# A change to a kernel

A Trainium2 kernel in Tile for eight cores. Each change is traced through the code before it is run; then its result is given, and at the end why.

## The inputs

From the reference program:

~~~python
kernel_name = 'mk_adj_resnorm_d1_adj_r2_11efc2'
_drawn_inputs = setup_float32
def setup_float32(seed: int=0):
    np.random.seed(seed)
    _w = jnp.asarray
    def _rec_inputs():
        import jax
        import jax.numpy as jnp
        _gk = jax.random.key(0)
        x = -0.0005207 + 1.001 * jax.random.normal(jax.random.fold_in(_gk, 1), (4096, 256), jnp.float32)
        _w = (1.0 + jnp.arange(4096, dtype=jnp.float32)) ** (-0.5)
        _w = _w / _w.mean()
        _pij = jnp.clip(0.00195312 * _w[:, None] * _w[None, :], 0.0, 1.0)
        _a = jax.random.uniform(jax.random.fold_in(_gk, 2), (4096, 4096)) < _pij
        _af = _a.astype(jnp.float32)
        adj = _af
        return (x, adj)
    x, adj = _rec_inputs()
    def _L0_gnn_setup():
        import jax, jax.numpy as jnp
        import numpy as np
        N = 2048
        INPUT_DIM = 256
        KEY_DIM = 64
        OUT_DIM = 256
        N_HEADS = 8
        def _xavier_normal(key, shape, gain):
            fan_in, fan_out = (shape[-2], shape[-1])
            std = gain * (2.0 / (fan_in + fan_out)) ** 0.5
            return jax.random.normal(key, shape, dtype=jnp.float32) * std
        key = jax.random.key(0)
        kx, ka, kk, kq, kv, ko = jax.random.split(key, 6)
        gain = 2.0 ** 0.5
        node_matrix = jax.random.normal(kx, (N, INPUT_DIM), dtype=jnp.float32)
        adjacency_matrix = jax.random.randint(ka, (N, N), 0, 2).astype(jnp.float32)
        Wks = _xavier_normal(kk, (N_HEADS, INPUT_DIM, KEY_DIM), gain)
        Wqs = _xavier_normal(kq, (N_HEADS, INPUT_DIM, KEY_DIM), gain)
        Wvs = _xavier_normal(kv, (N_HEADS, INPUT_DIM, KEY_DIM), gain)
        Wo = _xavier_normal(ko, (N_HEADS, KEY_DIM, OUT_DIM), gain)
        return {'node_matrix': node_matrix, 'adjacency_matrix': adjacency_matrix, 'Wks': Wks, 'Wqs': Wqs, 'Wvs': Wvs, 'Wo': Wo}
    _L0_gnn_all = _L0_gnn_setup()
    _L0_gnn_in = {k: v for k, v in _L0_gnn_all.items() if k in ('Wks', 'Wqs', 'Wvs', 'Wo')}
    del _L0_gnn_all
    return {'x': x, 'adj': adj, 'L0_gnn_Wks': _L0_gnn_in['Wks'], 'L0_gnn_Wqs': _L0_gnn_in['Wqs'], 'L0_gnn_Wvs': _L0_gnn_in['Wvs'], 'L0_gnn_Wo': _L0_gnn_in['Wo']}
def setup_float32(seed=0):
    import zlib
    import numpy as np
    out = dict(_drawn_inputs(seed))
    spreads = {}
    factors = {}
    for name, (base, spread) in spreads.items():
        noise = np.random.default_rng([zlib.crc32(name.encode()), seed]).standard_normal(out[name].shape)
        drawn = base * np.exp(spread * noise) if base else spread * noise
        out[name] = jnp.asarray(drawn.astype(out[name].dtype))
    for name, factor in factors.items():
        out[name] = (out[name] * factor).astype(out[name].dtype)
    return out
def setup_inputs():
    return {k: jnp.asarray(v).astype(jnp.bfloat16) for k, v in setup_float32(0).items()}
~~~

## The kernel

This version passes the check below. Parts that the changes do not touch are left out, as marked.

~~~python
import ml_dtypes
import numpy as np
import concourse.bass as bass
from concourse import mybir
dt = mybir.dt
ALU = mybir.AluOpType
ACTF = mybir.ActivationFunctionType
AX = mybir.AxisListType
BF, F32, I32, U32 = dt.bfloat16, dt.float32, dt.int32, dt.uint32
BIG = 1.0e16
BLOCKS = ((0, 512, 48), (512, 1024, 40), (1536, 1024, 32), (2560, 1024, 24), (3584, 512, 16))
NCAND = sum(b[2] for b in BLOCKS)
# ... lines 13 to 26 left out
def constants():
# ... lines 28 to 30 left out
    perm = np.zeros((128, 4, 512), np.float32)
    perm[n % 128, n // 128, 16 * g + k] = 1
    ind = np.zeros((128, 4, 32), np.float32)
    ind[n % 128, n // 128, g] = 2.0 ** (k + 8)
    p = np.arange(128)
    sel = np.zeros((128, 4, 2, 8, 16), np.float32)
    for t in range(4):
        for lq in range(8):
            for kk in range(16):
                sel[p % 32 == 8 * t + lq, t, kk // 8, lq, kk] = 1
    msk = np.zeros((128, 4, 32), np.float32)
    msk[p, p // 32, :] = 1
    rep = np.zeros((128, 8, 8, 16), np.float32)
    for h in range(8):
        rep[p, p // 16, h, p % 16] = -BIG
    ident = np.eye(128, dtype=np.float32)
    bits = np.zeros((128, NCAND + 5), np.int32)
    o = 0
    for start, _, cap in BLOCKS:
        bits[:, o : o + cap] = 0x40000000 | start // 512
        o += cap
    bits[:, :NCAND] |= (p // 32 << 3)[:, None]
    bits[:, NCAND] = 1 << (p % 8)
    q = 16 * g + k
    bits[q % 128, NCAND + 1 + q // 128] = n
    iota = np.arange(256, dtype=np.float32)[None, :].astype(bf)
    first = np.concatenate([ind.reshape(128, -1), ident], 1).astype(bf)
    rest = np.concatenate([a.reshape(128, -1) for a in (perm, sel, msk, rep)], 1).astype(bf)
    return first, rest, np.ascontiguousarray(bits), iota
def kernel(tc, ins, outs):
    nc = tc.nc
    x, adj = ins["x"], ins["adj"]
    wk, wq, wv, wo = (ins["L0_gnn_" + n] for n in ("Wks", "Wqs", "Wvs", "Wo"))
    out = outs[0]
    pid = nc.partition_id()
    c_first, c_rest, c_bits, c_iota = constants()
    d_first = nc.inline_tensor(c_first, name="c_first")
    d_rest = nc.inline_tensor(c_rest, name="c_rest")
    d_bits = nc.inline_tensor(c_bits, name="c_bits")
    d_iota = nc.inline_tensor(c_iota, name="c_iota")
    adj_n = adj[:, :].rearrange("(u p r) m -> r p u m", u=4, r=8)
    x_n = x[:, :].rearrange("(u p r) d -> r p u d", u=4, r=8)
    out_n = out[:, :].rearrange("(n r) d -> n (r d)", r=8)
    with tc.sbuf_pool(name="per", bufs=1) as per:
        first = per.tile([128, 256], BF, name="first")
        rest = per.tile([128, c_rest.shape[1]], BF, name="rest")
        bits = per.tile([128, NCAND + 5], I32, name="bits")
        iota = per.tile([128, 256], BF, name="iota")
        ones = per.tile([128, 32], BF, name="ones")
        eps = per.tile([128, 1], F32, name="eps")
        A = [per.tile([128, 4, cols], BF, name=f"A{b}") for b, (_, cols, _) in enumerate(BLOCKS)]
        xn = per.tile([128, 4, 256], BF, name="xn")
        xq = per.tile([128, 4, 256], BF, name="xq")
        GT = per.tile([128, 2, 32, 128], BF, name="GT")
        YT = per.tile([128, 2, 8, 512], BF, name="YT")
        wq_s = per.tile([128, 2, 8, 64], BF, name="wq_s")
        wk_s = per.tile([128, 2, 8, 64], BF, name="wk_s")
        wv_s = per.tile([128, 2, 8, 64], BF, name="wv_s")
        wo_s = per.tile([128, 4, 256], BF, name="wo_s")
        nc.vector.memset(ones[:], 1.0)
        nc.vector.memset(iota[:], 0.0)
        nc.vector.memset(eps[:], 1e-5)
        nc.scalar.dma_start(out=first[:], in_=d_first[:, :])
        nc.scalar.preload_act_table_set("natural_log_exp_and_others")
        nc.scalar.dma_start(out=iota[0:1, :], in_=d_iota[:, :])
        for b, (start, cols, _) in enumerate(BLOCKS):
            nc.sync.dma_start(out=A[b][:], in_=adj_n[bass.ds(pid, 1), :, :, start : start + cols])
            if b == 1:
                nc.sync.dma_start(out=bits[:], in_=d_bits[:, :])
        nc.sync.dma_start(out=xn[:], in_=x_n[bass.ds(pid, 1), :, :, :])
        nc.sync.dma_start(out=rest[:, 0:2048], in_=d_rest[:, 0:2048])
        for w, ws in ((wq, wq_s), (wk, wk_s)):
            for c in range(2):
                nc.sync.dma_start(out=ws[:, c, :, :], in_=w[:, c * 128 : (c + 1) * 128, :].rearrange("h d k -> d h k"))
        nc.sync.dma_start(out=rest[:, 2048:], in_=d_rest[:, 2048:])
        for c in range(2):
            nc.sync.dma_start(out=wv_s[:, c, :, :], in_=wv[:, c * 128 : (c + 1) * 128, :].rearrange("h d k -> d h k"))
        nc.sync.dma_start(out=wo_s[:], in_=wo[:, :, :].rearrange("(a b) k o -> (b k) a o", b=2))
        ind = first[:, 0:128].rearrange("p (u l) -> p u l", u=4)
        ident = first[:, 128:256]
        perm = rest[:, 0:2048].rearrange("p (u q) -> p u q", u=4)
        sel = rest[:, 2048:3072].rearrange("p (t h f) -> p t h f", t=4, h=2)
        msk = rest[:, 3072:3200].rearrange("p (s r) -> p s r", s=4)
        rep = rest[:, 3200:4224].rearrange("p (l f) -> p l f", l=8)
        bit = bits[:, NCAND : NCAND + 1]
# ... lines 116 to 162 stand in the diff
    idxS = fs.tile([128, 16], U32, name="idxS")
    B4 = fs.tile([128, 4, 192], BF, name="B4")
    B0 = fs.tile([128, 512], BF, name="B0")
    cand = fs.tile([128, NCAND], F32, name="cand")
    ki = fs.tile([128, NCAND], I32, name="ki")
# ... lines 168 to 175 stand in the diff
                v = A[b][:, u, lo - start : hi - start].rearrange("p (n r) -> p n r", r=8)[:, :, bass.ds(pid, 1)]
                d = slice((lo - 1024 * u) // 8, (hi - 1024 * u) // 8)
                if b == 0:
                    nc.vector.tensor_tensor(out=v, in0=v, in1=ident[:, d].unsqueeze(2), op=ALU.max)
# ... lines 180 to 185 stand in the diff
        io = iota.rearrange("p (e a) -> p e a", e=8)[:, :, 0 : n // 8]
        for s in range(4):
            nc.tensor.matmul(pw[32 * s : 32 * s + 32, 0:n], lhsT=ones, rhs=io, start=True, stop=False, tile_position=(0, 32 * s))
            for u in range(4):
                nc.tensor.matmul(pw[32 * s : 32 * s + 32, 0:n], lhsT=ind[:, u, :], rhs=av[:, u, s, :, :], start=False, stop=u == 3, tile_position=(0, 32 * s))
        key = fs.tile([128, 256], F32, name="key", bufs=2)
        src = pw
        for r in range(cap // 8):
            m8 = cand[:, o + 8 * r : o + 8 * r + 8]
            nc.vector.max(out=m8, in_=src[:, 0:n])
            if r < cap // 8 - 1:
# ... lines 197 to 203 stand in the diff
    sp = fs.tile([32, 64], I32, name="sp")
    k2f, srtf, spf = k2[:].bitcast(F32), srt[:].bitcast(F32), sp[:].bitcast(F32)
    def merge(lo, hi):
        for r in range(lo, hi):
            nc.vector.max(out=srtf[:, 8 * r : 8 * r + 8], in_=k2f)
            if r < 15:
                nc.vector.match_replace(out=k2f, in_to_replace=srtf[:, 8 * r : 8 * r + 8], in_values=k2f, imm_value=0.0)
    merge(0, 4)
    nodes(nc, fs, srt[:, 0:32], 128, 32, "m", idxM[:, 0:1, :])
    merge(4, 9)
    c3 = fs.tile([32, 4, 40], F32, name="c3")
    for s in range(4):
        (nc.scalar.copy if s % 2 else nc.vector.tensor_copy)(c3[:, s, :], srtf[32 * s : 32 * s + 32, 32:72])
    c3v = c3[:].rearrange("p s r -> p (s r)")
    for q in range(8):
        nc.vector.max(out=spf[:, 8 * q : 8 * q + 8], in_=c3v)
        if q < 7:
            nc.vector.match_replace(out=c3v, in_to_replace=spf[:, 8 * q : 8 * q + 8], in_values=c3v, imm_value=0.0)
    st = fs.tile([32, 2, 32], U32, name="st")
    nodes(nc, fs, sp[:], 32, 64, "s", st[:])
    stv = st[:].rearrange("p a (x y) -> p a x y", y=2)
# ... lines 225 to 231 stand in the diff
        return t
    pairs = [4, 5, 6, 7, 0, 1, 2, 3, 8, 9, 10, 11, 12, 13, 14, 15]
    members = {pr: [2 * pr, 2 * pr + 1] if pr else [1] for pr in pairs}
    xm, xs = {}, {}
    def main_rows(prs):
        for pr in prs:
            for l in members[pr]:
                xm[l] = gather(idxM[:, 0, l : l + 1], "xm", 31)
# ... lines 240 to 253 stand in the diff
    xqT = fs.tile([128, 2, 512], BF, name="xqT")
    QT = fs.tile([128, 4, 512], BF, name="QT")
    for c in range(2):
        pt = pp.tile([128, 4, 128], BF, name="pt2", tag="b")
        for a in range(4):
            nc.tensor.transpose(pt[:, a, :], wk_s[:, c, 2 * a : 2 * a + 2, :].rearrange("p a b -> p (a b)"), ident)
        nc.scalar.copy(wkT[:, :, c, :], pt[:])
    for t in (1, 0, 2, 3):
        ts = slice(128 * t, 128 * t + 128)
        pt = pp.tile([128, 256], F32, name="pxq", tag="b")
        for u in range(4):
            nc.tensor.matmul(pt[:], lhsT=perm[:, u, ts], rhs=xn[:, u, :], start=u == 0, stop=u == 3)
        nc.scalar.copy(xq[:, t, :], pt[:])
        pt = pp.tile([128, 2, 128], BF, name="pxt", tag="b")
        for c in range(2):
            nc.tensor.transpose(pt[:, c, :], xq[:, t, 128 * c : 128 * c + 128], ident)
        nc.scalar.copy(xqT[:, :, ts], pt[:])
        pq = pp.tile([128, 4, 128], F32, name="pq", tag="b")
        for a in range(4):
            for c in range(2):
                nc.tensor.matmul(pq[:, a, :], lhsT=wq_s[:, c, 2 * a : 2 * a + 2, :].rearrange("p a b -> p (a b)"), rhs=xqT[:, c, ts], start=c == 0, stop=c == 1)
        nc.scalar.mul(QT[:, :, ts], pq[:], 0.125)
        for c in range(2):
            for par in range(2):
                pg = pp.tile([128, 4, 128], F32, name="pg", tag="d")
                for i in range(4):
# ... lines 280 to 346 stand in the diff
        o = 0
        for b, (_, _, cap) in enumerate(BLOCKS):
            o += cap
            nc.vector.tensor_scalar(ovf[:, b : b + 1], cand[:, o - 1 : o], 256.0, None, ALU.is_ge)
        lim = float(np.array([0x40000000 | 1 << 13], np.int32).view(np.float32)[0])
        nc.vector.tensor_scalar(ovf[:, 5:6], srtf[:, 127:128], lim, None, ALU.is_ge)
        nc.vector.tensor_scalar(ovf[:, 6:7], srtf[:, SEG : SEG + 1], lim, None, ALU.is_ge)
        nc.vector.memset(ovf[:, 7:8], 0.0)
        nc.vector.tensor_scalar(ovf[0:32, 7:8], spf[:, 63:64], lim, None, ALU.is_ge)
        for s in range(4):
            nc.vector.memset(ovf[32 * s : 32 * s + 1, 6:8], 0.0)
# ... lines 358 to 423 stand in the diff
    t2 = pool.tile([p, n], I32, name="t2" + tag)
    t3 = pool.tile([p, n], I32, name="t3" + tag)
    nc.vector.tensor_scalar(t1[:], keys, 7, 9, ALU.bitwise_and, ALU.logical_shift_left)
    nc.vector.tensor_scalar(t2[:], keys, 10, 7, ALU.logical_shift_right, ALU.bitwise_and)
    nc.vector.scalar_tensor_tensor(t3[:], keys, 0x3F8, t2[:], ALU.bitwise_and, ALU.bitwise_or)
    nc.vector.tensor_tensor(out=t1[:], in0=t1[:], in1=t3[:], op=ALU.add)
    nc.vector.transpose(out=dst.rearrange("p a l -> p (a l)"), in_=t1[:].bitcast(U32))
def spread(nc, pool, keys, p, n, sel, msk, dst, tag, ts=(0, 1, 2, 3)):
    wb = pool.tile([p, 2, n], I32, name="wb" + tag, bufs=2)
    nc.vector.tensor_scalar(wb[:, 0, :], keys, 13, 255, ALU.logical_shift_right, ALU.bitwise_and)
    nc.vector.tensor_scalar(wb[:, 1, :], keys, 21, 255, ALU.logical_shift_right, ALU.bitwise_and)
    if msk is None:
        w = pool.tile([p, 2, n], BF, name="w" + tag)
        nc.vector.tensor_copy(out=w[:], in_=wb[:])
    else:
        w = pool.tile([p, 2, 4 * n], BF, name="w" + tag, bufs=2)
        for i in range(2):
            nc.vector.tensor_tensor(
                out=w[:, i, :].rearrange("p (s r) -> p s r", s=4),
                in0=wb[:, i, :].unsqueeze(1).to_broadcast([p, 4, n]),
                in1=msk,
                op=ALU.mult,
            )
    for j, t in enumerate(ts):
        for i in range(2):
            nc.tensor.matmul(dst[:, j, :], lhsT=sel[0:p, t, i, :], rhs=w[:, i, :], start=i == 0, stop=i == 1)
def unset(nc, pool, src, bit, dst, shape, tag):
    a = pool.tile(shape, I32, name="ua" + tag)
    nc.scalar.copy(a[:], src)
    nc.vector.tensor_scalar(a[:], a[:], bit, None, ALU.bitwise_and)
    nc.vector.tensor_scalar(dst, a[:], 0.0, None, ALU.is_equal)
def dense(tc, x, A, GT, YT, perm, ident):
    nc = tc.nc
    with tc.sbuf_pool(name="dn", bufs=1) as dn, tc.psum_pool(name="dnp", bufs=2) as pp:
        X = dn.tile([128, 32, 256], BF, name="X")
        XT = dn.tile([128, 2, 4096], BF, name="dXT")
        nc.sync.dma_start(out=X[:], in_=x[:, :].rearrange("(c p) d -> p c d", p=128))
        for a in A:
            nc.vector.tensor_scalar(a[:], a[:], -1.0, None, ALU.add)
        for half in range(2):
            for b in range(8):
                pt = pp.tile([128, 4, 128], BF, name="dpt")
                for i in range(4):
                    nc.tensor.transpose(pt[:, i, :], X[:, 4 * b + i, half * 128 : half * 128 + 128], ident)
                nc.vector.tensor_copy(out=XT[:, half, 512 * b : 512 * b + 512], in_=pt[:].rearrange("p a b -> p (a b)"))
        S = dn.tile([128, 4096], F32, name="dS")
        P = dn.tile([128, 4096], BF, name="dP")
        PT = dn.tile([128, 32, 128], BF, name="dPT")
        R = dn.tile([128, 4, 8, 16], BF, name="dR")
        mx8 = dn.tile([128, 8], F32, name="mx8")
        nm = dn.tile([128, 1], F32, name="dnm")
        sm = dn.tile([128, 1], F32, name="dsm")
        with tc.For_i(0, 32, 1) as l:
            sl = perm.rearrange("p u (l k) -> p u l k", k=16)[:, :, bass.ds(l, 1), :]
            for u in range(4):
                nc.vector.tensor_scalar(R[:, u, :, :], sl[:, u, :, :].to_broadcast([128, 8, 16]), BIG, None, ALU.mult)
            for b in range(8):
                a, o = next((A[i], 512 * b - s) for i, (s, w, _) in enumerate(BLOCKS) if s <= 512 * b < s + w)
                ps = pp.tile([128, 512], F32, name="dps")
                for c in range(2):
                    nc.tensor.matmul(ps[:], lhsT=GT[:, c, bass.ds(l, 1), :].rearrange("p a f -> p (a f)"), rhs=XT[:, c, 512 * b : 512 * b + 512], start=c == 0, stop=False)
                for u in range(4):
                    nc.tensor.matmul(ps[:], lhsT=R[:, u, :, :].rearrange("p h k -> p (h k)"), rhs=a[:, u, o : o + 512], start=False, stop=u == 3)
                nc.scalar.copy(S[:, 512 * b : 512 * b + 512], ps[:])
                nc.vector.reduce_max(out=mx8[:, b : b + 1], in_=ps[:], axis=AX.X)
            nc.vector.tensor_reduce(out=nm[:], in_=mx8[:], axis=AX.X, op=ALU.max, negate=True)
            nc.scalar.activation(P[:], S[:], ACTF.Exp, bias=nm[:], accum_out=sm[:])
            nc.vector.reciprocal(sm[:], sm[:])
            nc.vector.tensor_scalar(P[:], P[:], sm[:], None, ALU.mult)
            for b in range(8):
                pt = pp.tile([128, 4, 128], BF, name="dpt")
                for i in range(4):
                    nc.tensor.transpose(pt[:, i, :], P[:, (4 * b + i) * 128 : (4 * b + i + 1) * 128], ident)
                nc.vector.tensor_copy(out=PT[:, 4 * b : 4 * b + 4, :], in_=pt[:])
            py = pp.tile([128, 2, 128], F32, name="dpy")
            for c in range(2):
                for b in range(32):
                    nc.tensor.matmul(py[:, c, :], lhsT=X[:, b, c * 128 : c * 128 + 128], rhs=PT[:, b, :], start=b == 0, stop=b == 31)
            for c in range(2):
                nc.vector.tensor_copy(
                    out=YT[:, c, :, :].rearrange("p h (l k) -> p h l k", k=16)[:, :, bass.ds(l, 1), :],
                    in_=py[:, c, :].rearrange("p (h l k) -> p h l k", l=1, k=16),
                )
~~~

## The check

Each version is built for the chip and then run in the instruction-level simulator with its race detector on. The run must end, and the outputs must be finite and agree with the reference within bounds. A version can fail by a data race, a semaphore race, a deadlock, NaN or inf, wrong values, a read of memory that it has not written, or a refusal by the build. The simulator fills memory that was never written with NaN and refuses most reads of bytes that still belong to an earlier tile. Tile gives a tile its slot at its first write; tiles of one tag take their slots in the order in which the code first writes them, while other ready work may be reordered; a deadlock over slots is found when the kernel is built.

## Change 1, to the kernel above

~~~diff
--- before.py
+++ after.py
@@ -116,47 +116,63 @@
         rows = bits[:, NCAND + 1 :].bitcast(U32)
         every = [per.tile([128, 8, 256], BF, name=f"every{t}") for t in range(4)]
         flags = per.tile([128, 8, 16], BF, name="flags")
-        def tail(t, sb, pp, cc, recv):
-            pz = pp.tile([128, 4, 128], F32, name="pz", tag="d")
-            for a in range(4):
-                for b in range(2):
-                    for c in range(2):
-                        nc.tensor.matmul(pz[64 * b : 64 * b + 64, a, :], lhsT=wv_s[:, c, 2 * a + b, :], rhs=YT[:, c, 2 * a + b, 128 * t : 128 * t + 128], start=c == 0, stop=c == 1)
-            ZT = sb.tile([128, 4, 128], BF, name="ZT", bufs=2)
-            nc.scalar.copy(ZT[:], pz[:])
-            po = pp.tile([128, 256], F32, name="po", tag="b")
-            nc.tensor.matmul(po[:], lhsT=ident, rhs=xq[:, t, :], start=True, stop=False)
-            for a in range(4):
-                nc.tensor.matmul(po[:], lhsT=ZT[:, a, :], rhs=wo_s[:, a, :], start=False, stop=a == 3)
-            st = sb.tile([128, 6], F32, name="bst", bufs=2)
-            mv = sb.tile([128, 2], F32, name="mv", bufs=2)
-            rs = sb.tile([128, 2], F32, name="rs", bufs=2)
-            mine = sb.tile([128, 256], BF, name="mine", bufs=4)
-            nc.vector.bn_stats(out=st[:], in_=po[:])
-            nc.vector.bn_aggr(out=mv[:], in_=st[:])
-            nc.scalar.activation(rs[:, 0:1], mv[:, 1:2], ACTF.Ln, bias=eps[:])
-            nc.scalar.activation(rs[:, 1:2], rs[:, 0:1], ACTF.Exp, scale=-0.5)
-            nc.vector.tensor_scalar(mine[:], po[:], mv[:, 0:1], rs[:, 1:2], ALU.subtract, ALU.mult)
-            cc.remote_dma_broadcast_einops(every[t][:], mine[:], remote_sem=recv, repeat="R p f -> S p R f")
-            cc.wait_inc(recv, 16, acquire=[every[t][:]])
+        class Tail:
+            def __init__(self, t, sb, pp):
+                self.t, self.sb, self.pp = t, sb, pp
+            def heads(self):
+                t = self.t
+                self.pz = self.pp.tile([128, 4, 128], F32, name="pz", tag="e", bufs=1)
+                for a in range(4):
+                    for b in range(2):
+                        for c in range(2):
+                            nc.tensor.matmul(self.pz[64 * b : 64 * b + 64, a, :], lhsT=wv_s[:, c, 2 * a + b, :], rhs=YT[:, c, 2 * a + b, 128 * t : 128 * t + 128], start=c == 0, stop=c == 1)
+            def heads_out(self):
+                self.ZT = self.sb.tile([128, 4, 128], BF, name="ZT", bufs=2)
+                nc.scalar.copy(self.ZT[:], self.pz[:])
+            def outputs(self):
+                self.po = self.pp.tile([128, 256], F32, name="po", tag="e", bufs=1)
+                nc.tensor.matmul(self.po[:], lhsT=ident, rhs=xq[:, self.t, :], start=True, stop=False)
+                for a in range(4):
+                    nc.tensor.matmul(self.po[:], lhsT=self.ZT[:, a, :], rhs=wo_s[:, a, :], start=False, stop=a == 3)
+            def moments(self):
+                st = self.sb.tile([128, 6], F32, name="bst", bufs=2)
+                self.mv = self.sb.tile([128, 2], F32, name="mv", bufs=2)
+                nc.vector.bn_stats(out=st[:], in_=self.po[:])
+                nc.vector.bn_aggr(out=self.mv[:], in_=st[:])
+            def norm(self):
+                rs = self.sb.tile([128, 2], F32, name="rs", bufs=2)
+                self.mine = self.sb.tile([128, 256], BF, name="mine", bufs=4)
+                nc.scalar.activation(rs[:, 0:1], self.mv[:, 1:2], ACTF.Ln, bias=eps[:])
+                nc.scalar.activation(rs[:, 1:2], rs[:, 0:1], ACTF.Exp, scale=-0.5)
+                nc.vector.tensor_scalar(self.mine[:], self.po[:], self.mv[:, 0:1], rs[:, 1:2], ALU.subtract, ALU.mult)
+        def send(t, mine, cc):
+            cc.remote_dma_broadcast_einops(every[t][:], mine[:], remote_sem=cc.sems[t], repeat="R p f -> S p R f")
+            cc.wait_inc(cc.sems[t], 16, acquire=[every[t][:]])
+        stores = []
         def store(t):
-            nc.gpsimd.indirect_dma_start(
+            one = nc.gpsimd.indirect_dma_start(
                 out=out_n, out_offset=bass.IndirectOffsetOnAxis(ap=rows[:, t : t + 1], axis=0), in_=every[t][:].rearrange("p r d -> p (r d)"), in_offset=None
             )
+            for other in stores:
+                tc.declare_no_dep(one.ins, other, reason="the tiles hold different rows")
+            stores.append(one.ins)
         group = [list(range(8))]
         with tc.sbuf_pool(name="fast", bufs=1) as fs, tc.psum_pool(name="fastp", bufs=2) as pp:
             with tc.collective(replica_groups=group, shared_outs=[flags[:]] + [e[:] for e in every], sems=5) as cc:
-              with tc.manual_schedule(engines={mybir.EngineType.Pool}):
-                full = attention(tc, x, pid, A, xn, xq, GT, YT, wq_s, wk_s, ind, ident, iota, ones, perm, sel, msk, rep, bit, bits, flags, fs, pp, cc, tail, store)
+                full = attention(tc, x, pid, A, xn, xq, GT, YT, wq_s, wk_s, ind, ident, iota, ones, perm, sel, msk, rep, bit, bits, flags, fs, pp, cc, Tail, send, store)
         with tc.If(full > 0):
             dense(tc, x, A, GT, YT, perm, ident)
             with tc.sbuf_pool(name="again", bufs=1) as sb, tc.psum_pool(name="againp", bufs=2) as pp:
                 with tc.collective(replica_groups=group, shared_outs=[e[:] for e in every], sems=4) as cc:
                     for t in range(4):
-                        tail(t, sb, pp, cc, cc.sems[t])
+                        tl = Tail(t, sb, pp)
+                        for stage in (tl.heads, tl.heads_out, tl.outputs, tl.moments, tl.norm):
+                            stage()
+                        send(t, tl.mine, cc)
+                stores.clear()
                 for t in range(4):
                     store(t)
-def attention(tc, x, pid, A, xn, xq, GT, YT, wq_s, wk_s, ind, ident, iota, ones, perm, sel, msk, rep, bit, bits, flags, fs, pp, cc, tail, store):
+def attention(tc, x, pid, A, xn, xq, GT, YT, wq_s, wk_s, ind, ident, iota, ones, perm, sel, msk, rep, bit, bits, flags, fs, pp, cc, Tail, send, store):
     nc = tc.nc
     ovf = fs.tile([128, 8], F32, name="ovf")
     idxM = fs.tile([128, 4, 32], U32, name="idxM")
@@ -168,8 +184,10 @@
     k2 = fs.tile([128, NCAND], I32, name="k2")
     nid = fs.tile([128, 128], BF, name="nid")
     nc.vector.tensor_scalar(nid[:], ident, -1.0, 1.0, ALU.mult, ALU.add)
-    o = 0
-    for b, (start, cols, cap) in enumerate(BLOCKS):
+    PSs = [fs.tile([128, 2, 128], BF, name=f"PS{i}") for i in range(4)]
+    for t in PSs:
+        nc.vector.memset(t[:], 0.0)
+    for b, (start, cols, _) in enumerate(BLOCKS):
         for u in range(4):
             lo, hi = max(start, 1024 * u), min(start + cols, 1024 * u + 1024)
             if lo < hi:
@@ -180,6 +198,8 @@
                 else:
                     nc.gpsimd.tensor_tensor(out=v, in0=v, in1=nid[:, d].unsqueeze(2), op=ALU.mult)
                     nc.gpsimd.tensor_tensor(out=v, in0=v, in1=ident[:, d].unsqueeze(2), op=ALU.add)
+    o = 0
+    for b, (start, cols, cap) in enumerate(BLOCKS):
         n = cols // 4
         pw = pp.tile([128, 256], F32, name="pw", tag="a")
         av = A[b][:].rearrange("p u (a s e) -> p u s e a", s=4, e=8)
@@ -197,7 +217,7 @@
                 nc.vector.match_replace(out=key[:, 0:n], in_to_replace=m8, in_values=src[:, 0:n], imm_value=-1.0)
                 src = key
         sl = slice(o, o + cap)
-        (nc.gpsimd if b < 4 else nc.vector).tensor_copy(out=ki[:, sl], in_=cand[:, sl])
+        (nc.scalar.copy if b < 4 else nc.vector.tensor_copy)(ki[:, sl], cand[:, sl])
         nc.vector.scalar_tensor_tensor(k2[:, sl], ki[:, sl], 5, bits[:, sl], ALU.logical_shift_left, ALU.bitwise_or)
         o += cap
     srt = fs.tile([128, 128], I32, name="srt")
@@ -225,7 +245,7 @@
     for par in range(2):
         for hi in range(2):
             d = 64 * par + 32 * hi
-            nc.vector.tensor_copy(out=idxS[d : d + 32, :], in_=stv[:, hi, :, par])
+            spilled = nc.vector.tensor_copy(out=idxS[d : d + 32, :], in_=stv[:, hi, :, par])
     def gather(idx, name, bufs):
         t = fs.tile([128, 256], BF, name=name, bufs=bufs)
         nc.gpsimd.indirect_dma_start(out=t[:], out_offset=None, in_=x[:, :], in_offset=bass.IndirectOffsetOnAxis(ap=idx, axis=0))
@@ -240,14 +260,111 @@
     def spill_rows(prs):
         for pr in prs:
             xs[pr] = gather(idxS[:, pr : pr + 1], "xs", 16)
-    main_rows(pairs[0:6])
-    spill_rows(pairs[0:4])
-    main_rows(pairs[6:8])
-    spill_rows(pairs[4:8])
-    pb = pp.tile([128, 4, 128], F32, name="pb", tag="c")
+    class Pair:
+        def __init__(self, pr):
+            self.pr, self.gs = pr, members[pr]
+            self.g0 = self.gs[0] % 2
+        def rows(self):
+            self.pt = pp.tile([128, 2, 3, 128], BF, name="ptx", tag="a")
+            for c in range(2):
+                for l in self.gs:
+                    nc.tensor.transpose(self.pt[:, c, 2 * (l % 2), :], xm[l][:, c * 128 : c * 128 + 128], ident)
+                nc.tensor.transpose(self.pt[:, c, 1, :], xs[self.pr][:, c * 128 : c * 128 + 128], ident)
+        def rows_out(self):
+            self.XT = fs.tile([128, 2, 3, 128], BF, name="XT", bufs=3)
+            nc.scalar.copy(self.XT[:, :, self.g0 : 3, :], self.pt[:, :, self.g0 : 3, :])
+        def scores(self):
+            XTv = self.XT[:].rearrange("p c b r -> p c (b r)").rearrange("p c (g r) -> p c g r", g=2)
+            self.ps = ps = pp.tile([128, 2, 192], F32, name="ps", tag="b")
+            for l in self.gs:
+                i = l % 2
+                nc.tensor.matmul(ps[:, i, :], lhsT=GT[:, 0, l, :], rhs=XTv[:, 0, i, :], start=True, stop=False)
+                m, q = (64, 0) if i else (0, 128)
+                nc.tensor.matmul(ps[:, i, m : m + 128], lhsT=rep[:, l % 8, :], rhs=B4[:, l // 8, 0:128], start=False, stop=False, skip_group_check=True)
+                nc.tensor.matmul(ps[:, i, q : q + 64], lhsT=rep[:, l % 8, :], rhs=B4[:, l // 8, 128:192], start=False, stop=False, skip_group_check=True)
+                nc.tensor.matmul(ps[:, i, :], lhsT=GT[:, 1, l, :], rhs=XTv[:, 1, i, :], start=False, stop=True)
+        def top(self):
+            self.nm = fs.tile([128, 2], F32, name="nm", bufs=3)
+            nc.vector.tensor_reduce(out=self.nm[:, self.g0 : 2], in_=self.ps[:, self.g0 : 2, :], axis=AX.X, op=ALU.max, negate=True)
+        def exps(self):
+            self.P = fs.tile([128, 2, 192], BF, name="P", bufs=3)
+            self.sm = fs.tile([128, 2], F32, name="sm", bufs=3)
+            for l in self.gs:
+                i = l % 2
+                nc.scalar.activation(self.P[:, i, :], self.ps[:, i, :], ACTF.Exp, bias=self.nm[:, i : i + 1], accum_out=self.sm[:, i : i + 1])
+        def scale(self):
+            P, sm, g0 = self.P, self.sm, self.g0
+            if g0:
+                nc.vector.memset(P[:, 0, 128:192], 0.0)
+            nc.vector.reciprocal(sm[:, g0:2], sm[:, g0:2])
+            for l in self.gs:
+                i = l % 2
+                nc.vector.tensor_scalar(P[:, i, :], P[:, i, :], sm[:, i : i + 1], None, ALU.mult)
+        def turn(self):
+            self.pt = pp.tile([128, 3, 128], BF, name="ptp", tag="c", bufs=1)
+            Pv = self.P[:].rearrange("p g r -> p (g r)")
+            for i in range(self.g0, 3):
+                nc.tensor.transpose(self.pt[:, i, :], Pv[:, 128 * i : 128 * i + 128], ident)
+        def turn_out(self):
+            self.PT = fs.tile([128, 2, 128], BF, name="PT", bufs=3)
+            self.PS = PSs[self.pr % 4]
+            nc.vector.tensor_copy(out=self.PT[:, self.g0 : 2, :], in_=self.pt[:, 2 * self.g0 : 3 : 2, :])
+            for l in self.gs:
+                i = l % 2
+                nc.vector.tensor_copy(out=self.PS[64 * i : 64 * i + 64, i, :], in_=self.pt[64 * i : 64 * i + 64, 1, :])
+        def sums(self):
+            self.py = pp.tile([128, 2, 2, 128], F32, name="py", tag="d")
+            for l in self.gs:
+                i = l % 2
+                for c in range(2):
+                    nc.tensor.matmul(self.py[:, i, c, :], lhsT=xm[l][:, c * 128 : c * 128 + 128], rhs=self.PT[:, i, :], start=True, stop=False)
+                    nc.tensor.matmul(self.py[:, i, c, :], lhsT=xs[self.pr][:, c * 128 : c * 128 + 128], rhs=self.PS[:, i, :], start=False, stop=True)
+        def sums_out(self):
+            dst = YT[:, :, :, 32 * self.pr + 16 * self.g0 : 32 * self.pr + 32].rearrange("p c h (g k) -> p (c h) g k", k=16)
+            src = self.py[:, self.g0 : 2, :, :].rearrange("p g c (h k) -> p (c h) g k", k=16)
+            (nc.vector.tensor_copy if self.pr % 2 else nc.scalar.copy)(dst, src)
+    class Heavy:
+        def rows(self):
+            self.pt = pp.tile([128, 2, 512], BF, name="ptx0", tag="a")
+            for c in range(2):
+                for i in range(4):
+                    nc.tensor.transpose(self.pt[:, c, 128 * i : 128 * i + 128], xg[i][:, c * 128 : c * 128 + 128], ident)
+        def rows_out(self):
+            self.XT = fs.tile([128, 2, 512], BF, name="XT0")
+            nc.scalar.copy(self.XT[:], self.pt[:])
+        def scores(self):
+            self.ps = pp.tile([128, 512], F32, name="ps0", tag="b")
+            for c in range(2):
+                nc.tensor.matmul(self.ps[:], lhsT=GT[:, c, 0, :], rhs=self.XT[:, c, :], start=c == 0, stop=False)
+            nc.tensor.matmul(self.ps[:], lhsT=rep[:, 0, :], rhs=B0[:], start=False, stop=True)
+        def top(self):
+            self.nm = fs.tile([128, 1], F32, name="nm0")
+            nc.vector.tensor_reduce(out=self.nm[:], in_=self.ps[:], axis=AX.X, op=ALU.max, negate=True)
+        def exps(self):
+            self.sm = fs.tile([128, 1], F32, name="sm0")
+            self.P = fs.tile([128, 512], BF, name="P0")
+            nc.scalar.activation(self.P[:], self.ps[:], ACTF.Exp, bias=self.nm[:], accum_out=self.sm[:])
+        def scale(self):
+            nc.vector.reciprocal(self.sm[:], self.sm[:])
+            nc.vector.tensor_scalar(self.P[:], self.P[:], self.sm[:], None, ALU.mult)
+        def turn(self):
+            self.pt = pp.tile([128, 4, 128], BF, name="ptp0", tag="c", bufs=1)
+            for i in range(4):
+                nc.tensor.transpose(self.pt[:, i, :], self.P[:, 128 * i : 128 * i + 128], ident)
+        def turn_out(self):
+            self.PT = fs.tile([128, 4, 128], BF, name="PT0")
+            nc.vector.tensor_copy(out=self.PT[:], in_=self.pt[:])
+        def sums(self):
+            self.py = pp.tile([128, 2, 128], F32, name="py0", tag="d")
+            for c in range(2):
+                for i in range(4):
+                    nc.tensor.matmul(self.py[:, c, :], lhsT=xg[i][:, c * 128 : c * 128 + 128], rhs=self.PT[:, i, :], start=i == 0, stop=i == 3)
+        def sums_out(self):
+            nc.scalar.copy(YT[:, :, :, 0:16].rearrange("p c h k -> p (c h) k"), self.py[:].rearrange("p c (h k) -> p (c h) k", k=16))
+    pb = pp.tile([128, 4, 128], F32, name="pb", tag="c", bufs=1)
     spread(nc, fs, srt[:, 0:32], 128, 32, sel, msk, pb, "m")
     unset(nc, fs, pb[:], bit, B4[:, :, 0:128], [128, 4, 128], "m")
-    pb = pp.tile([128, 4, 64], F32, name="pb2", tag="c")
+    pb = pp.tile([128, 4, 64], F32, name="pb2", tag="c", bufs=1)
     spread(nc, fs, sp[:], 32, 64, sel, None, pb, "s")
     unset(nc, fs, pb[:], bit, B4[:, :, 128:192], [128, 4, 64], "s")
     wkT = fs.tile([128, 4, 2, 128], BF, name="wkT")
@@ -280,67 +397,12 @@
                     nc.tensor.matmul(pg[:, i, :], lhsT=wkT[64 * par : 64 * par + 64, i, c, :], rhs=QT[64 * par : 64 * par + 64, i, ts], start=True, stop=True)
                 dst = GT[:, c, 8 * t : 8 * t + 8, :].rearrange("p l (i b k) -> p b l i k", b=2, k=16)[:, par]
                 nc.scalar.copy(dst, pg[:].rearrange("p i (l k) -> p l i k", k=16))
-    PSs = [fs.tile([128, 2, 128], BF, name=f"PS{i}") for i in range(4)]
-    for t in PSs:
-        nc.gpsimd.memset(t[:], 0.0)
-    def pair(pr):
-        gs = members[pr]
-        pt = pp.tile([128, 2, 3, 128], BF, name="ptx", tag="a")
-        for c in range(2):
-            for l in gs:
-                nc.tensor.transpose(pt[:, c, 2 * (l % 2), :], xm[l][:, c * 128 : c * 128 + 128], ident)
-            nc.tensor.transpose(pt[:, c, 1, :], xs[pr][:, c * 128 : c * 128 + 128], ident)
-        g0 = gs[0] % 2
-        XT = fs.tile([128, 2, 3, 128], BF, name="XT", bufs=3)
-        nc.scalar.copy(XT[:, :, g0:3, :], pt[:, :, g0:3, :])
-        XTv = XT[:].rearrange("p c b r -> p c (b r)").rearrange("p c (g r) -> p c g r", g=2)
-        ps = pp.tile([128, 2, 192], F32, name="ps", tag="b")
-        for l in gs:
-            i = l % 2
-            nc.tensor.matmul(ps[:, i, :], lhsT=GT[:, 0, l, :], rhs=XTv[:, 0, i, :], start=True, stop=False)
-            m, q = (64, 0) if i else (0, 128)
-            nc.tensor.matmul(ps[:, i, m : m + 128], lhsT=rep[:, l % 8, :], rhs=B4[:, l // 8, 0:128], start=False, stop=False, skip_group_check=True)
-            nc.tensor.matmul(ps[:, i, q : q + 64], lhsT=rep[:, l % 8, :], rhs=B4[:, l // 8, 128:192], start=False, stop=False, skip_group_check=True)
-            nc.tensor.matmul(ps[:, i, :], lhsT=GT[:, 1, l, :], rhs=XTv[:, 1, i, :], start=False, stop=True)
-        nm = fs.tile([128, 2], F32, name="nm", bufs=3)
-        nc.vector.tensor_reduce(out=nm[:, g0:2], in_=ps[:, g0:2, :], axis=AX.X, op=ALU.max, negate=True)
-        P = fs.tile([128, 2, 192], BF, name="P", bufs=3)
-        if g0:
-            nc.vector.memset(P[:, 0, 128:192], 0.0)
-        sm = fs.tile([128, 2], F32, name="sm", bufs=3)
-        for l in gs:
-            i = l % 2
-            nc.scalar.activation(P[:, i, :], ps[:, i, :], ACTF.Exp, bias=nm[:, i : i + 1], accum_out=sm[:, i : i + 1])
-        nc.vector.reciprocal(sm[:, g0:2], sm[:, g0:2])
-        for l in gs:
-            i = l % 2
-            nc.vector.tensor_scalar(P[:, i, :], P[:, i, :], sm[:, i : i + 1], None, ALU.mult)
-        pt = pp.tile([128, 3, 128], BF, name="ptp", tag="c")
-        PT = fs.tile([128, 2, 128], BF, name="PT", bufs=3)
-        PS = PSs[pr % 4]
-        Pv = P[:].rearrange("p g r -> p (g r)")
-        for i in range(3):
-            if i or not g0:
-                nc.tensor.transpose(pt[:, i, :], Pv[:, 128 * i : 128 * i + 128], ident)
-        nc.vector.tensor_copy(out=PT[:, g0:2, :], in_=pt[:, 2 * g0 : 3 : 2, :])
-        for l in gs:
-            i = l % 2
-            nc.vector.tensor_copy(out=PS[64 * i : 64 * i + 64, i, :], in_=pt[64 * i : 64 * i + 64, 1, :])
-        py = pp.tile([128, 2, 2, 128], F32, name="py", tag="d")
-        for c in range(2):
-            for l in gs:
-                i = l % 2
-                nc.tensor.matmul(py[:, i, c, :], lhsT=xm[l][:, c * 128 : c * 128 + 128], rhs=PT[:, i, :], start=True, stop=False)
-                nc.tensor.matmul(py[:, i, c, :], lhsT=xs[pr][:, c * 128 : c * 128 + 128], rhs=PS[:, i, :], start=False, stop=True)
-        dst = YT[:, :, :, 32 * pr + 16 * g0 : 32 * pr + 32].rearrange("p c h (g k) -> p (c h) g k", k=16)
-        src = py[:, g0:2, :, :].rearrange("p g c (h k) -> p (c h) g k", k=16)
-        (nc.vector.tensor_copy if pr % 2 else nc.scalar.copy)(dst, src)
     def heavy_lists():
-        merge(9, 16)
+        with tc.issue_after(spilled.ins):
+            merge(9, 16)
         nodes(nc, fs, srt[:, 32:128], 128, 96, "x", idxM[:, 1:4, :])
-        xg = [gather(idxM[:, i, 0:1], f"xg{i}", 1) for i in range(4)]
         nc.scalar.copy(B0[:, 0:128], B4[:, 0, 0:128])
-        pb = pp.tile([128, 3, 128], F32, name="pb3", tag="c")
+        pb = pp.tile([128, 3, 128], F32, name="pb3", tag="c", bufs=1)
         for i in range(3):
             spread(nc, fs, srt[:, 32 + 32 * i : 64 + 32 * i], 128, 32, sel, msk, pb[:, i : i + 1, :], "m", ts=(0,))
         unset(nc, fs, pb[:], bit, B0[:, 128:512].rearrange("p (a b) -> p a b", a=3), [128, 3, 128], "x")
@@ -358,66 +420,74 @@
         flag = fs.tile([128, 16], BF, name="flag")
         nc.vector.memset(flag[:], 0.0)
         nc.vector.tensor_reduce(out=flag[:, 0:1], in_=ovf[:], axis=AX.X, op=ALU.max)
+        return flag
+    flag = heavy_lists()
+    E = mybir.EngineType
+    with tc.manual_schedule(engines={E.PE, E.Activation, E.DVE, E.Pool}):
+        main_rows(pairs[0:6])
+        spill_rows(pairs[0:4])
+        main_rows(pairs[6:8])
+        spill_rows(pairs[4:8])
+        xg = [gather(idxM[:, i, 0:1], f"xg{i}", 1) for i in range(4)]
+        main_rows(pairs[8:12])
+        spill_rows(pairs[8:12])
         cc.remote_dma_broadcast_einops(flags[:], flag[:], remote_sem=cc.sems[4], repeat="R p f -> S p R f")
         cc.wait_inc(cc.sems[4], 16, acquire=[flags[:]])
-        return xg
-    def heavy(xg):
-        XT = fs.tile([128, 2, 512], BF, name="XT0")
-        for c in range(2):
-            pt = pp.tile([128, 512], BF, name="ptx", tag="a")
-            for i in range(4):
-                nc.tensor.transpose(pt[:, 128 * i : 128 * i + 128], xg[i][:, c * 128 : c * 128 + 128], ident)
-            nc.scalar.copy(XT[:, c, :], pt[:])
-        ps = pp.tile([128, 512], F32, name="ps0", tag="b")
-        for c in range(2):
-            nc.tensor.matmul(ps[:], lhsT=GT[:, c, 0, :], rhs=XT[:, c, :], start=c == 0, stop=False)
-        nc.tensor.matmul(ps[:], lhsT=rep[:, 0, :], rhs=B0[:], start=False, stop=True)
-        nm = fs.tile([128, 1], F32, name="nm0")
-        sm = fs.tile([128, 1], F32, name="sm0")
-        P = fs.tile([128, 512], BF, name="P0")
-        nc.vector.tensor_reduce(out=nm[:], in_=ps[:], axis=AX.X, op=ALU.max, negate=True)
-        nc.scalar.activation(P[:], ps[:], ACTF.Exp, bias=nm[:], accum_out=sm[:])
-        nc.vector.reciprocal(sm[:], sm[:])
-        nc.vector.tensor_scalar(P[:], P[:], sm[:], None, ALU.mult)
-        pt = pp.tile([128, 4, 128], BF, name="ptp0", tag="c")
-        for i in range(4):
-            nc.tensor.transpose(pt[:, i, :], P[:, 128 * i : 128 * i + 128], ident)
-        PT = fs.tile([128, 4, 128], BF, name="PT0")
-        nc.vector.tensor_copy(out=PT[:], in_=pt[:])
-        py = pp.tile([128, 2, 128], F32, name="py0", tag="d")
-        for c in range(2):
-            for i in range(4):
-                nc.tensor.matmul(py[:, c, :], lhsT=xg[i][:, c * 128 : c * 128 + 128], rhs=PT[:, i, :], start=i == 0, stop=i == 3)
-        for c in range(2):
-            nc.vector.tensor_copy(out=YT[:, c, :, 0:16], in_=py[:, c, :].rearrange("p (h k) -> p h k", k=16))
-    for pr in pairs[0:4]:
-        pair(pr)
-    xg = heavy_lists()
-    main_rows(pairs[8:12])
-    spill_rows(pairs[8:12])
-    tail(1, fs, pp, cc, cc.sems[1])
-    for pr in pairs[4:8]:
-        pair(pr)
-    heavy(xg)
-    main_rows(pairs[12:16])
-    spill_rows(pairs[12:16])
-    store(1)
-    tail(0, fs, pp, cc, cc.sems[0])
-    store(0)
-    for pr in pairs[8:12]:
-        pair(pr)
-    fr = fs.tile([128, 1], BF, name="fr")
-    nc.vector.tensor_reduce(out=fr[:], in_=flags[:, :, 0], axis=AX.X, op=ALU.max)
-    pov = pp.tile([1, 1], F32, name="pov", tag="c")
-    nc.tensor.matmul(pov[:], lhsT=fr[:], rhs=ones[:, 0:1], start=True, stop=True)
-    ovi = fs.tile([1, 1], I32, name="ovi")
-    nc.vector.tensor_copy(out=ovi[:], in_=pov[:])
-    tail(2, fs, pp, cc, cc.sems[2])
-    store(2)
-    for pr in pairs[12:16]:
-        pair(pr)
-    tail(3, fs, pp, cc, cc.sems[3])
-    store(3)
+        main_rows(pairs[12:16])
+        spill_rows(pairs[12:16])
+        items = [Pair(pr) for pr in pairs[0:8]] + [Heavy()] + [Pair(pr) for pr in pairs[8:16]]
+        tails = {3: Tail(1, fs, pp), 8: Tail(0, fs, pp), 12: Tail(2, fs, pp), 16: Tail(3, fs, pp)}
+        n = len(items)
+        for k in range(-1, n + 5):
+            it = lambda j: items[j] if 0 <= j < n else None
+            tl = lambda j: tails.get(j)
+            cur, nxt, prv, old = it(k), it(k + 1), it(k - 1), it(k - 2)
+            if cur:
+                cur.scores()
+            if nxt:
+                nxt.rows()
+            if cur:
+                cur.top()
+            if prv:
+                prv.turn()
+            if old:
+                old.sums()
+            if nxt:
+                nxt.rows_out()
+            if t := tl(k - 3):
+                t.outputs()
+            if t := tl(k - 2):
+                t.heads()
+            if cur:
+                cur.exps()
+            if t := tl(k - 2):
+                t.heads_out()
+            if prv:
+                prv.turn_out()
+            if t := tl(k - 3):
+                t.moments()
+            if old:
+                old.sums_out()
+            if cur:
+                cur.scale()
+            if t := tl(k - 3):
+                t.norm()
+            if k == 14:
+                send(1, tails[3].mine, cc)
+                send(0, tails[8].mine, cc)
+                store(1)
+                store(0)
+            if k == 15:
+                send(2, tails[12].mine, cc)
+                store(2)
+                fr = fs.tile([128, 1], BF, name="fr")
+                nc.vector.tensor_reduce(out=fr[:], in_=flags[:, :, 0], axis=AX.X, op=ALU.max)
+                pov = pp.tile([1, 1], F32, name="pov", tag="c", bufs=1)
+                nc.tensor.matmul(pov[:], lhsT=fr[:], rhs=ones[:, 0:1], start=True, stop=True)
+                ovi = fs.tile([1, 1], I32, name="ovi")
+                nc.vector.tensor_copy(out=ovi[:], in_=pov[:])
+        send(3, tails[16].mine, cc)
+        store(3)
     return nc.values_load(ovi[0:1, 0:1], min_val=0, max_val=128)
 def nodes(nc, pool, keys, p, n, tag, dst):
     t1 = pool.tile([p, n], I32, name="t1" + tag)
~~~

### Trace

1. The diff, hunk by hunk.
 - Hunk 1: `tail` becomes class `Tail` (heads, heads_out, outputs, moments, norm). `pz` and `po` move to PSUM tag "e", bufs=1. `send` is split out, and stores get `declare_no_dep`. The outer Pool manual schedule goes.
 - Hunks 2 and 3: the `PSs` memsets move to the start, on VectorE; the self-loop edit of A becomes its own loop; `o = 0` moves below it.
 - Hunk 4: the `ki` copy goes from GpSimd to ScalarE.
 - Hunk 5: `spilled` is kept.
 - Hunk 6: classes `Pair` and `Heavy`; tag "c" gets bufs=1; `ptx0` becomes one [128,2,512] tile.
 - Hunk 7: the old `pair` goes; `merge(9, 16)` is put behind `spilled`.
 - Hunk 8: the flag broadcast moves, and a software pipeline over k runs under a manual schedule of PE, Activation, DVE and Pool.

2. Does PSUM fit? Tags a, b and d take 2 banks each, c and e take 1 each: 8 of 8. The largest tiles are `ptx0` 2·512·2 = 2048 B, `ps0` 2048 B, `py` 4·128·4 = 2048 B, `pz` 2048 B, each one bank. The printed tags use exactly the space.

3. `o` in the A loops: the first loop uses only `start`, `cols`, u and b; the second sets `o = 0` and adds `cap`. Columns match. `ki` is int32 and `cand` float32, both SBUF, which ScalarE may read and write.

4. Moved memsets: each `PSs[i]` is [128,2,128] and is zeroed before any `turn_out`. `PSs[0]` serves pairs 4, 0, 8, 12. Pair 0 writes only i=1 and its sums read only i=1. Each half that is never written stays zero from the memset.

5. Could a bufs=1 slot of "c" deadlock in the fixed order? In trip k, `prv.turn()` writes `ptp` and `prv.turn_out()` reads it in the same trip, ahead of the next turn. `pov` at k=15 comes after that trip's `turn_out`, and its reader follows directly. No later instruction holds the slot.

6. Tag "e": tails have keys 3, 8, 12, 16. Heads run at k = key+2: 5, 10, 14, 18; outputs at key+3: 6, 11, 15, 19. `pz` is drained by `heads_out` in its own trip, `po` by `moments` and `norm` in its own trip. No two of these trips coincide, so the one bank suffices. The loop runs to k = n+4 = 21, past 19.

7. Rings in SBUF: `P`, `XT` and `PT` have 3 buffers. P of item j is written at k=j and last read at j+1. The xm tiles number 15·2+1 = 31, the bufs given; xs has 16. Item 4 (pair 0) has g0=1: `rows_out` fills blocks 1 and 2, and its score reads only columns 192:384. `scale` zeroes `P[:, 0, 128:192]` before `turn` reads blocks 1 and 2. All these are written first.

8. Which writes feed `heads`? `heads` reads `YT[:, c, 2 * a + b, 128 * t : 128 * t + 128]`. For `3: Tail(1, ...)` that is columns 128:256. These come from pairs 4 to 7, each writing 32·pr to 32·pr+32 in `sums_out`. Items 0 to 3 are pairs 4, 5, 6, 7, so key 3 names the last of them, pair 7, columns 224:256.

9. Run by hand. k=-1: only `nxt.rows()` and `rows_out()` of item 0. k=0: scores, top, exps and scale of item 0. k=1: its turn and turn_out. k=2: `old = it(0)`, its sums, then sums_out, so YT columns 128:160 are written. k=3 writes 160:192, and k=4 writes 192:224.

10. k=5: `old = it(3)`, so `old.sums()` fills `py` of pair 7 on the PE. Then `if t := tl(k - 2)` gives tails.get(3), and `t.heads()` is called. Only after `exps`, `heads_out`, `turn_out` and `moments` does `if old: old.sums_out()` write YT 224:256. Does anything put that write before the read? Tile builds its dependencies from the traced accesses, so the read of 224:256 has no earlier writer, and the later copy becomes a write after a read. PE, Activation and DVE also keep the written order here. The semaphores hold the copy behind the heads matmuls, not the reverse.

11. Did any earlier code fill YT 224:256? YT is a tile of the pool "per", with one buffer. No printed line memsets it, and the printed writers are `sums_out` and the `dense` branch, which comes later. Lines 358 to 423 of the old file are covered by the diff, and the part of `heavy_lists` left out deals with `ovf`. The bytes are therefore unwritten, the simulator's NaN fill, when the matmuls of k=5 stream them as the moving operand.

12. The same slip recurs. At k=10 `Tail(0)` reads columns 0:128, while `Heavy.sums_out` for 0:16 comes later in that trip. At k=14 pair 11 is missing and at k=18 pair 15. The removed code called `tail` after every `pair` of its group, so the order that existed there is lost.

13. Sends: `tails[3].mine` and `tails[8].mine` exist by k=6 and k=11, and `tails[12].mine` is made by `norm` at k=15 ahead of `send(2, ...)`. Every core sends 1, 0, 2, 3 on its own semaphore. The stores scatter disjoint rows, from `rows[:, t : t + 1]`, so the dropped dependency orders nothing needed.

14. Weighing: the slot counts and the semaphores look sound. The certain fault on every schedule is the read in `Tail.heads` at k=5 of YT 224:256 before `Pair.sums_out` of pair 7. It is met as a read of never-written memory; if only its NaN is noticed, it would show from `pz` onward as NaN. The forecast is a failure by the unwritten read.

Verdict before the run: it reads memory that it has not written, or goes out of bounds (chance of passing: 4 in 100).

### Result

The version read memory that it had not written, or went out of bounds.

~~~text
concourse.bass_interp.WorkerFailure: Worker process crashed during simulation: 1 (exit code 1), 2 (exit code 1), 3 (exit code 1), 4 (exit code 1), 5 (exit code 1), 6 (exit code 1), 7 (exit code 1), 8 (exit code 1)
Worker 1 raised RuntimeError: Attempt to read data for sbuf tensor YT_118 (id: 20) accessed memory that's partially uninitialized
(The other workers' errors are in this exception's `raised`, and on stderr.)
~~~

## Trying a fix

Step 10 found it, and step 12 its repeats: the message's `YT_118` is `YT`, partially uninitialized because columns 224:256 await `old.sums_out()` when `t.heads()` runs at k=5. Moving `sums_out` directly behind `old.sums()` supplies all four groups and leaves the sends' trips unchanged.

~~~diff
--- before.py
+++ after.py
@@ -453,4 +453,5 @@
             if old:
                 old.sums()
+                old.sums_out()
             if nxt:
                 nxt.rows_out()
@@ -467,6 +468,4 @@
             if t := tl(k - 3):
                 t.moments()
-            if old:
-                old.sums_out()
             if cur:
                 cur.scale()
~~~

At k=5, 10, 14 and 18 the last `sums_out` of each group now precedes `heads`, so all 128 columns are written. The copy waits only for `sums` on the PE, whose inputs come from earlier work; no wait cycle or extra PSUM slot appears. Tag "e" and the trips of `norm` and `send` stay unchanged. A pass is likely; the main risk is a later race or fault in the sends or undeclared store order, hidden by the first stop. Chance of passing: 82 in 100.

The patched version passed the check.

The run confirms the order: with `sums_out` ahead of `heads`, nothing unwritten is read (the patched version was not run on a chip). It cures the fault and keeps every stage in its trip. The move reaches past the four trips with heads: in every trip that has an `old` item the copy now stands before whichever of `rows_out`, `exps` and `turn_out` that trip runs. Moving `heads` and `heads_out` behind the old place of `sums_out` would also serve.

## Why change 1 failed

Tile's dependencies follow the traced order, so a write traced after a read becomes a write after the read and cannot come first. A consumer stage must therefore be called after its last producer's copy. In the first passing kernel `tail(1, ...)` followed the pairs 4 to 7.

A chip would be harmed too (not run): the code orders the matmul before the copy, so it would use stale SBUF bytes for a quarter of the rows of each tile 1 to 3, and for 16 of tile 0.

The trace in hindsight. The forecast was right. Steps 10 to 12 decided it, and the further cases (k=10, 14, 18) recount correctly.

Some phrases are false or incomplete, none bearing on the finding. Step 2's list of the largest tiles misses `pb`, `pq` and `pg`, also 2048 B each; its count of 8 banks stands. Step 10 lists `moments` among the calls ahead of the copy at k=5; `tl(k - 3)` is `tails.get(2)` there, which is None, so no `moments` runs in that trip. Step 5: "No later instruction holds the slot"; `ptp` takes tag "c" again at k=16 and k=17, in order after the reader of `pov`. Step 11: "the part of `heavy_lists` left out"; `heavy_lists` is printed whole, and its `ovf` lines are visible.

The patched version keeps the bufs=1 tags and `declare_no_dep`, so the check accepted those.

To carry over. When straight-line code becomes a software pipeline, find for each consumer stage the trip and the place within it of its last producer's write; a stage called ahead of that place, in the same trip or an earlier one, reads before that write, and Tile then orders the write after the read.
